# A change to a kernel

A Trainium2 kernel in raw Bass. Each change is traced through the code before it is run; then its result is given, and at the end why.

## The inputs

From the reference program:

~~~python
kernel_name = 'mk_conv_preact_d1_conv_nhwc512_f459be'
_drawn_inputs = setup_inputs
def setup_inputs(seed: int = 0):
    np.random.seed(seed)
    _w = jnp.asarray
    def _rec_inputs():
        import jax
        import jax.numpy as jnp
        _gk = jax.random.key(seed)
        x = -0.000125 + 0.9999 * jax.random.normal(jax.random.fold_in(_gk, 1), (16, 64, 64, 512), jnp.float32)
        return x
    x = _rec_inputs()
    def _L0_conv_setup():
        import jax, jax.numpy as jnp
        import numpy as np
        B, H, W, C = (16, 64, 64, 512)
        C2 = C // 2
        LN_EPS = 0.001
        key = jax.random.key(seed)
        ks = jax.random.split(key, 8)
        s = 0.02
        return {'x': jax.random.normal(ks[0], (B, H, W, C), dtype=jnp.float32), 'ch_wv_w': jax.random.normal(ks[1], (C, C2), dtype=jnp.float32) * s, 'ch_wv_b': jnp.zeros((C2,), jnp.float32), 'ch_wq_w': jax.random.normal(ks[2], (C, 1), dtype=jnp.float32) * s, 'ch_wq_b': jnp.zeros((1,), jnp.float32), 'ch_wz_w': jax.random.normal(ks[3], (C2, C), dtype=jnp.float32) * s, 'ch_wz_b': jnp.zeros((C,), jnp.float32), 'ln_gamma': jnp.ones((C,), jnp.float32), 'ln_beta': jnp.zeros((C,), jnp.float32), 'sp_wv_w': jax.random.normal(ks[4], (C, C2), dtype=jnp.float32) * s, 'sp_wv_b': jnp.zeros((C2,), jnp.float32), 'sp_wq_w': jax.random.normal(ks[5], (C, C2), dtype=jnp.float32) * s, 'sp_wq_b': jnp.zeros((C2,), jnp.float32)}
    _L0_conv_all = _L0_conv_setup()
    _L0_conv_in = {k: v for k, v in _L0_conv_all.items() if k in ('ch_wv_w', 'ch_wv_b', 'ch_wq_w', 'ch_wq_b', 'ch_wz_w', 'ch_wz_b', 'ln_gamma', 'ln_beta', 'sp_wv_w', 'sp_wv_b', 'sp_wq_w', 'sp_wq_b', )}
    del _L0_conv_all
    return {
        "x": x,
        "L0_conv_ch_wv_w": _L0_conv_in["ch_wv_w"],
        "L0_conv_ch_wv_b": _L0_conv_in["ch_wv_b"],
        "L0_conv_ch_wq_w": _L0_conv_in["ch_wq_w"],
        "L0_conv_ch_wq_b": _L0_conv_in["ch_wq_b"],
        "L0_conv_ch_wz_w": _L0_conv_in["ch_wz_w"],
        "L0_conv_ch_wz_b": _L0_conv_in["ch_wz_b"],
        "L0_conv_ln_gamma": _L0_conv_in["ln_gamma"],
        "L0_conv_ln_beta": _L0_conv_in["ln_beta"],
        "L0_conv_sp_wv_w": _L0_conv_in["sp_wv_w"],
        "L0_conv_sp_wv_b": _L0_conv_in["sp_wv_b"],
        "L0_conv_sp_wq_w": _L0_conv_in["sp_wq_w"],
        "L0_conv_sp_wq_b": _L0_conv_in["sp_wq_b"],
    }
def setup_inputs(seed=0):
    import zlib
    import numpy as np
    out = dict(_drawn_inputs(seed))
    spreads = {'L0_conv_ch_wv_b': (0.0, 1.134),
     'L0_conv_ch_wz_b': (0.0, 0.345),
     'L0_conv_ln_gamma': (1.0, 0.6),
     'L0_conv_ln_beta': (0.0, 0.8),
     'L0_conv_sp_wv_b': (0.0, 2.0),
     'L0_conv_sp_wq_b': (0.0, 2.0)}
    factors = {'L0_conv_ch_wv_w': 8.0,
     'L0_conv_ch_wq_w': 8.0,
     'L0_conv_sp_wv_w': 25.089,
     'L0_conv_sp_wq_w': 64.0}
    for name, (base, spread) in spreads.items():
        noise = np.random.default_rng([zlib.crc32(name.encode()), seed]).standard_normal(out[name].shape)
        drawn = base * np.exp(spread * noise) if base else spread * noise
        out[name] = jnp.asarray(drawn.astype(out[name].dtype))
    for name, factor in factors.items():
        out[name] = (out[name] * factor).astype(out[name].dtype)
    return out
~~~

## The kernel

This version passes the check below. Lines that stand in the diff are not repeated here, as marked.

~~~python
from contextlib import ExitStack
import concourse.bass as bass
from concourse import mybir
F32 = mybir.dt.float32
BF16 = mybir.dt.bfloat16
ALU = mybir.AluOpType
ACT = mybir.ActivationFunctionType
AX = mybir.AxisListType
P = 128
IMAGES, TOKENS, C = 16, 64 * 64, 512
TILES = TOKENS // P
J = C // P
D = C // 2
H = D // P
GROUP = 16
CHUNK = 8
# ... lines 17 to 32 stand in the diff
class Image:
    def __init__(self, b, slot, use):
        self.b, self.slot, self.use = b, slot, use
    def at(self, count, n):
        return self.b * count + n
def comes(value):
    return not isinstance(value, int) or value > 0
def image(i, off):
    return Image(i * 2 + off, off % 2, i + off // 2)
def build(nc, x, w, out):
    ctx = ExitStack()
    with ctx:
        def sb(name, shape, dt=F32):
            return ctx.enter_context(nc.sbuf_tensor(name, shape, dt))
        def sem(name):
            return ctx.enter_context(nc.semaphore(name))
        xs = sb("xs", [P, 2, TILES, C])
        stage = sb("stage", [P, 2, CHUNK, C])
        shiftb = sb("shiftb", [P, 4, C])
        q_junk = sb("q_junk", [P, 2, C], BF16)
        t_junk = sb("t_junk", [P, 2, C], BF16)
        partial = sb("partial", [P, C])
# ... lines 55 to 62 stand in the diff
        ones = sb("ones", [P, P])
        block16 = sb("block16", [P, P])
        sel = sb("sel", [P, 4])
        wq_col = sb("wq_col", [P, J])
        bv_col = sb("bv_col", [P, H])
        bz_col = sb("bz_col", [P, J])
        gamma = sb("gamma", [P, J])
        beta = sb("beta", [P, J])
        bv2_col = sb("bv2_col", [P, H])
        bq2_row = sb("bq2_row", [1, D])
        bq = sb("bq", [P, 1])
        bq_part = sb("bq_part", [P, 1])
        stat = sb("stat", [P, 2, 2 * J])
        gstat = sb("gstat", [P, 2, 2 * J])
        m2 = sb("m2", [P, J])
        var = sb("var", [P, J])
        rs = sb("rs", [P, 2, J])
        wqs = sb("wqs", [P, J])
        mwq = sb("mwq", [P, J])
        mwq_sum = sb("mwq_sum", [P, 1])
        qdot = sb("qdot", [P, TILES])
        logit = sb("logit", [P, TILES])
        lmax = sb("lmax", [P, 1])
        one_max = sb("one_max", [1, 1])
        neg_row = sb("neg_row", [1, P])
        neg_max = sb("neg_max", [P, 1])
        prob = sb("prob", [P, TILES])
        mass = sb("mass", [P, 1])
# ... lines 91 to 105 stand in the diff
        zden = sb("zden", [P, J])
        cw = sb("cw", [P, J])
        ucol = sb("ucol", [P, J])
        wcol = sb("wcol", [P, J])
        ycent = sb("ycent", [P, J])
        ymean = sb("ymean", [P, J])
        qrow = sb("qrow", [1, D])
        qmax = sb("qmax", [1, 1])
        arow = sb("arow", [1, D])
        asum = sb("asum", [1, 1])
        ainv = sb("ainv", [1, 1])
        acol = sb("acol", [P, H])
        kcol = sb("kcol", [P, J])
        terms = sb("terms", [P, J])
        vm = sb("vm", [P, 1])
        vm_ab = sb("vm_ab", [P, 1])
        shift = sb("shift", [P, 1])
        tdot = sb("tdot", [P, TILES])
        texp = sb("texp", [P, TILES])
        tden = sb("tden", [P, TILES])
        gate = sb("gate", [P, 2, TILES])
        halves = sb("halves", [P, J])
        def bank(name):
            return ctx.enter_context(nc.psum_tensor(name, [P, C], F32))
        gram_ps = bank("gram_ps")
        sum_ps = bank("sum_ps")
        weighted_ps = bank("weighted_ps")
        wq_ps = bank("wq_ps")
        v_ps = bank("v_ps")
        small = bank("small")
        gain_ps = [bank("gain0"), bank("gain1")]
        ev = {name: sem(name) for name in EVENTS}
        loaded = [[sem(f"loaded_{s}_{k}") for k in range(CHUNKS)] for s in range(2)]
# ... lines 139 to 144 stand in the diff
        t_dotted = sem("t_dotted")
        gate_exp = sem("gate_exp")
        gate_den = sem("gate_den")
        gate_done = sem("gate_done")
# ... lines 149 to 158 stand in the diff
            with engine.Fori(0, (IMAGES - 2) // 2) as i:
                phase(image(i, 0), image(i, 1), image(i, 2))
                phase(image(i, 1), image(i, 2), image(i, 3))
            last = IMAGES - 1
            phase(image(last // 2, 0), image(last // 2, 1), None)
        LAST = image((IMAGES - 1) // 2, 1)
        @block.sync
        def _(sp):
            def load(img, k):
                if not (isinstance(img.b, int) and img.b < 2):
                    sp.wait_ge(scaled, img.at(TILES, CHUNK * (k + 1) - 2 * TILES))
                sp.dma_start(xs[:, img.slot, k * CHUNK:(k + 1) * CHUNK, :],
# ... lines 171 to 177 stand in the diff
                for k in range(CHUNKS):
                    if nxt:
                        load(nxt, k)
                    if prev:
                        store(prev, k)
            for dst, src in ((wq_col, w["ch_wq_w"]), (bv_col, w["ch_wv_b"]), (bz_col, w["ch_wz_b"]),
                             (gamma, w["ln_gamma"]), (beta, w["ln_beta"]), (bv2_col, w["sp_wv_b"]),
                             (bq2_row, w["sp_wq_b"].rearrange("(o d) -> o d", o=1)),
                             (bq, w["ch_wq_b"].rearrange("(o d) -> o d", o=1).to_broadcast([P, 1]))):
# ... lines 187 to 196 stand in the diff
            for s in range(2):
                sp.wait_ge(stored[s], 16 * IMAGES * CHUNKS // 2)
        @block.gpsimd
        def _(pool):
            nc.gpsimd.memset(ident[:], 0.0).then_inc(made, 1)
            nc.gpsimd.memset(ones[:], 1.0).then_inc(made, 1)
            nc.gpsimd.memset(block16[:], 1.0 / GROUP).then_inc(made, 1)
            nc.gpsimd.memset(sel[:, 0:1], 1.0 / (SW * TOKENS)).then_inc(made, 1)
            nc.gpsimd.memset(sel[:, 1:2], 1.0 / SW).then_inc(made, 1)
            nc.gpsimd.memset(neg_row[:], -1.0).then_inc(made, 1)
            nc.gpsimd.memset(halves[:], -0.5).then_inc(made, 1)
            pool.wait_ge(made, 7)
            nc.gpsimd.affine_select(out=ident[:], in_=ident[:], compare_op=ALU.not_equal, fill=1.0, base=0,
                                    pattern=[[-1, P]], channel_multiplier=1).then_inc(made, 1)
            blocks = block16[:].rearrange("p (g e) -> p g e", e=GROUP)
            nc.gpsimd.affine_select(out=blocks, in_=blocks, compare_op=ALU.is_ge, fill=0.0, base=0,
                                    pattern=[[-GROUP, P // GROUP], [0, GROUP]], channel_multiplier=1
                                    ).then_inc(made, 1)
            pool.wait_ge(made, CONSTS)
            nc.gpsimd.affine_select(out=blocks, in_=blocks, compare_op=ALU.is_ge, fill=0.0, base=GROUP - 1,
# ... lines 217 to 229 stand in the diff
            def layer_power(img):
                pool.wait_ge(ev["z_var"], img.b + 1)
# ... lines 232 to 248 stand in the diff
                for t in range(lo, hi):
# ... lines 250 to 258 stand in the diff
                    nc.scalar.activation(gain_ps[t % 2][:], u_row[:, img.slot, :], ACT.Identity, scale=s,
                                         bias=1.0).then_inc(gain_done, 1)
            def gate_exps(img, k):
                act.wait_ge(t_dotted, img.at(TILES, (k + 1) * CHUNK))
                c = slice(k * CHUNK, (k + 1) * CHUNK)
                nc.scalar.activation(texp[:, c], tdot[:, c], ACT.Exp, scale=-1.0, bias=shift[:]
                                     ).then_inc(gate_exp, 1)
            def stats(img):
                act.wait_ge(ev["stat_ps"], img.b + 1)
# ... lines 268 to 314 stand in the diff
            def gram(img, lo, hi):
                for t in range(lo, hi):
                    if t % CHUNK == 0:
                        pe.wait_ge(loaded[img.slot][t // CHUNK], img.use * 16 + 16)
                    if t == 0:
                        if comes(img.at(1, 0)):
                            pe.wait_ge(ev["square_col"], img.at(1, 0))
                        if comes(img.at(1, 0)):
                            pe.wait_ge(ev["sum_copied"], img.at(1, 0))
                    tile = xs[:, img.slot, t, :]
                    s = (t % STRIPS) * SW
                    nc.tensor.matmul(sum_ps[s:s + SW, :], ones[:, 0:SW], tile, start=t < STRIPS,
                                     stop=t >= TILES - STRIPS)
                    for j in range(J):
                        cols = slice(j * P, (j + 1) * P)
                        last = nc.tensor.matmul(gram_ps[:, cols], tile[:, cols], tile[:, cols],
                                                start=t == 0 and j == 0, stop=t == TILES - 1 and j == J - 1,
                                                skip_group_check=True)
                    if t == TILES - 1:
                        last.then_inc(ev["stat_ps"], 1)
            def row(dst, column_diag):
                return nc.tensor.matmul(dst[:], ones[:], column_diag[:].rearrange("p j c -> p (j c)"),
                                        start=True, stop=True)
            def stats(img):
                pe.wait_ge(ev["sum_copied"], img.b + 1)
                for j in range(J):
                    last = nc.tensor.matmul(small[:, j:j + 1], partial[:, j * P:(j + 1) * P], sel[:, 0:1],
                                            start=True, stop=True)
                last.then_inc(ev["stat_group_ps"], 1)
                pe.wait_ge(ev["stat_mean"], img.b + 1)
                pe.wait_ge(ev["square_col"], img.b + 1)
                nc.tensor.matmul(small[:, 8:8 + 2 * J], block16[:], stat[:, img.slot, :], start=True,
                                        stop=True).then_inc(ev["stat_group"], 1)
                pe.wait_ge(ev["mwq_col"], img.b + 1)
                nc.tensor.matmul(small[:, 16:17], ones[:], mwq_sum[:], start=True, stop=True)
                pe.wait_ge(ev["wq_diag"], img.b + 1)
                row(wq_ps, diag).then_inc(ev["wq_row"], 1)
            def softmax(cur):
                pe.wait_ge(ev["logits_max"], cur.b + 1)
                nc.tensor.transpose(small[0:1, P:2 * P], lmax[:], ident[:]).then_inc(ev["max_t"], 1)
                pe.wait_ge(ev["max_one"], cur.b + 1)
                nc.tensor.matmul(small[:, 17:18], neg_row[:], one_max[:], start=True, stop=True).then_inc(ev["max_ps"], 1)
                pe.wait_ge(ev["probs"], cur.b + 1)
                nc.tensor.matmul(small[:, 18:19], ones[:], mass[:], start=True, stop=True).then_inc(ev["mass_ps"], 1)
                for t in range(TILES):
                    s = (t % STRIPS) * SW
                    last = nc.tensor.matmul(weighted_ps[s:s + SW, :], prob[:, t:t + 1].to_broadcast([P, SW]),
                                            xs[:, cur.slot, t, :], start=t < STRIPS, stop=t >= TILES - STRIPS)
                last.then_inc(ev["weighted_ps"], 1)
            def columns(dst, weight, rhs, blocks, depth):
                for o in range(blocks):
                    for i in range(depth):
# ... lines 367 to 388 stand in the diff
                                            stop=j == J - 1)
# ... lines 390 to 395 stand in the diff
                                            start=True, stop=True)
                last.then_inc(ev["a_ps"], 1)
                pe.wait_ge(ev["w_diag"], cur.b + 1)
                pe.wait_ge(ev["u_row"], cur.b + 1)
# ... lines 400 to 405 stand in the diff
                nc.tensor.matmul(small[:, 48:49], ones[:], vm_ab[:], start=True, stop=True
                                 ).then_inc(ev["shift_ps"], 1)
            def phase(prev, cur, nxt):
# ... lines 409 to 424 stand in the diff
            v = nc.vector
            dve.wait_ge(made, CONSTS + 1)
            dve.wait_ge(vectors_in, 16 * 8)
            v.tensor_scalar(bq_part[:], bq[:], 1.0 / P, None, ALU.mult).then_inc(bq_parted, 1)
            dve.wait_ge(bq_parted, 1)
            def dots(img, lo, hi, row_ps, dst, junk, dotted):
                for t in range(lo, hi):
                    if comes(img.at(TILES, t - 1)):
                        dve.wait_ge(dotted, img.at(TILES, t - 1))
                    v.tensor_tensor_reduce(out=junk[:, t % 2, :], in0=xs[:, img.slot, t, :], in1=row_ps[:],
                                           scale=1.0, scalar=0.0, op0=ALU.mult, op1=ALU.add,
                                           accum_out=dst[:, t:t + 1]).then_inc(dotted, 1)
            def q_dots(img, lo, hi):
                dots(img, lo, hi, wq_ps, qdot, q_junk, q_dotted)
            def gate_dots(img, lo, hi):
                dots(img, lo, hi, v_ps, tdot, t_junk, t_dotted)
            def gates(img, k):
                c = slice(k * CHUNK, (k + 1) * CHUNK)
                dve.wait_ge(gate_exp, img.at(CHUNKS, k + 1))
                v.tensor_scalar(tden[:, c], texp[:, c], 1.0, None, ALU.add).then_inc(gate_den, 1)
                dve.wait_ge(gate_den, img.at(CHUNKS, k + 1))
                v.reciprocal(gate[:, img.slot, c], tden[:, c]).then_inc(gate_done, 1)
            def scale(img, lo, hi):
                for t in range(lo, hi):
                    k, r = t // CHUNK, t % CHUNK
                    if r == 0:
                        if comes(img.at(16 * CHUNKS // 2, 16 * (k // 2))):
                            dve.wait_ge(stored[k % 2], img.at(16 * CHUNKS // 2, 16 * (k // 2)))
                    dve.wait_ge(gain_done, img.at(TILES, t + 1))
                    v.tensor_tensor(stage[:, k % 2, r, :], xs[:, img.slot, t, :], gain_ps[t % 2][:],
                                    ALU.mult).then_inc(scaled, 1)
            def diagonal(column, img, name):
                ins = v.tensor_tensor(diag[:], ident[:].unsqueeze(1).to_broadcast([P, J, P]),
                                      column.unsqueeze(2).to_broadcast([P, J, P]), ALU.mult)
                ins.then_inc(ev[name], 1)
            def stats(img, fill):
                dve.wait_ge(ev["stat_ps"], img.b + 1)
                for j in range(J):
                    last = v.tensor_tensor_reduce(out=diag[:, j, :],
                                                  in0=gram_ps[:, j * P:(j + 1) * P], in1=ident[:],
                                                  scale=1.0 / TOKENS, scalar=0.0, op0=ALU.mult, op1=ALU.add,
                                                  accum_out=stat[:, img.slot, J + j:J + j + 1])
                last.then_inc(ev["square_col"], 1)
# ... lines 468 to 474 stand in the diff
                dve.wait_ge(ev["stat_group_sb"], img.b + 1)
                v.tensor_tensor(m2[:], g[:, 0:J], g[:, 0:J], ALU.mult).then_inc(ev["stat_m2"], 1)
                dve.wait_ge(ev["stat_m2"], img.b + 1)
# ... lines 478 to 484 stand in the diff
                diagonal(wqs[:], img, "wq_diag")
# ... lines 486 to 492 stand in the diff
                        scale(prev, lo, hi)
# ... lines 494 to 556 stand in the diff
                v.reciprocal(cw[:], zden[:]).then_inc(ev["cw"], 1)
                dve.wait_ge(ev["cw"], cur.b + 1)
                v.tensor_tensor(ucol[:], cw[:], r, ALU.mult).then_inc(ev["u"], 1)
                dve.wait_ge(ev["u"], cur.b + 1)
                v.tensor_tensor(ymean[:], ycent[:], ucol[:], ALU.mult).then_inc(ev["y_mean"], 1)
# ... lines 562 to 583 stand in the diff
                dve.wait_ge(ev["w_ps"], cur.b + 1)
                diagonal(kcol[:], cur, "v_diag")
                v.tensor_tensor_reduce(out=terms[:], in0=kcol[:], in1=m, scale=1.0, scalar=0.0, op0=ALU.mult,
                                       op1=ALU.add, accum_out=vm[:]).then_inc(ev["shift_a"], 1)
                dve.wait_ge(ev["shift_a"], cur.b + 1)
# ... lines 589 to 595 stand in the diff
                gate_dots(cur, 0, 8)
                gates(cur, 0)
                gate_dots(cur, 8, 16)
                gates(cur, 1)
# ... lines 600 to 627 stand in the diff
    build(nc, w["x"], w, out)
    return run(nc, [arrays], core_ids=[0]).results[0]["out"]
~~~

## The check

Each version is built for the chip and then run in the instruction-level simulator with its race detector on. The run must end, and the outputs must be finite and agree with the reference within bounds. A version can fail by a data race, a semaphore race, a deadlock, NaN or inf, wrong values, a read of memory that it has not written, or a refusal by the build. The simulator fills memory that was never written with NaN and refuses most reads of bytes that still belong to an earlier tile.

## Change 1, to the kernel above

~~~diff
--- before.py
+++ after.py
@@ -17,16 +17,14 @@
 CHUNKS = TILES // CHUNK
 STRIPS = 4
 SW = P // STRIPS
-PAIR = 2
 GN_EPS, LN_EPS = 1e-5, 1e-3
 EVENTS = (
-    "sum_copied", "square_col", "stat_ps", "stat_mean", "stat_group_ps", "stat_group", "stat_group_sb", "stat_m2", "stat_var",
-    "rs", "wq_col", "mwq_col", "wq_diag", "wq_row",
+    "sum_copied", "square_col", "stat_ps", "stat_mean", "stat_group_ps", "stat_group", "stat_group_sb", "stat_m2",
+    "stat_var", "rs", "wq_col", "mwq_col", "wq_diag", "wq_row",
     "logits_max", "max_t", "max_one", "max_ps", "max_neg", "probs",
     "weighted_ps", "mass_ps", "weighted", "mass_inv", "pooled_ps", "pooled_n", "pooled",
-    "v_ps", "v", "z_ps", "z", "z_mean_ps", "z_mean", "z_cent", "z_sq", "z_var_ps", "z_var", "z_rstd",
-    "z_norm", "z_gamma", "z_beta", "z_exp", "z_den", "cw", "u", "w", "y_cent", "y_mean",
-    "q_ps", "q_row", "q_max", "q_exp", "q_inv", "a_ps", "a", "k_ps", "v_col",
+    "z_ps", "z", "z_sq", "z_var_ps", "z_var", "z_rstd", "z_gamma", "z_beta", "z_exp", "z_den", "cw", "u", "w",
+    "y_cent", "y_mean", "q_ps", "q_row", "q_max", "q_exp", "q_inv", "a_ps", "a", "k_ps", "v_col",
     "shift_a", "shift_b", "shift_ps", "shift", "v_diag", "v_row", "u_diag", "u_ps", "u_row", "w_diag", "w_ps",
     "w_row",
 )
@@ -55,8 +53,9 @@
         diag = sb("diag", [P, J, P])
         u_row = sb("u_row", [P, 2, C])
         w_row = sb("w_row", [P, 2, C])
-        wv = sb("wv", [P, J, D])
-        wz = sb("wz", [P, H, C])
+        wvz = sb("wvz", [P, J, C])
+        wvz_sum = sb("wvz_sum", [P, J])
+        wvz_mean = sb("wvz_mean", [P, J])
         wq2 = sb("wq2", [P, J, D])
         wv2t = sb("wv2t", [P, H, C])
         ident = sb("ident", [P, P])
@@ -91,15 +90,14 @@
         inv_mass = sb("inv_mass", [P, 1])
         pool_n = sb("pool_n", [P, J])
         pool_y = sb("pool_y", [P, J])
-        vcol = sb("vcol", [P, H])
-        zcol = sb("zcol", [P, J])
-        zmean = sb("zmean", [P, 1])
+        bvz = sb("bvz", [P, J])
+        bvz_sum = sb("bvz_sum", [P, 1])
+        bvz_mean = sb("bvz_mean", [P, 1])
         zcent = sb("zcent", [P, J])
         zjunk = sb("zjunk", [P, J])
         zsq = sb("zsq", [P, 1])
         zvar = sb("zvar", [P, 1])
         zrstd = sb("zrstd", [P, 1])
-        znorm = sb("znorm", [P, J])
         zgam = sb("zgam", [P, J])
         zbet = sb("zbet", [P, J])
         zexp = sb("zexp", [P, J])
@@ -139,6 +137,13 @@
         stored = [sem(f"stored_{s}") for s in range(2)]
         vectors_in = sem("vectors_in")
         weights_in = sem("weights_in")
+        spatial_in = sem("spatial_in")
+        product_ps = sem("product_ps")
+        product_sum = sem("product_sum")
+        product_mean = sem("product_mean")
+        product = sem("product")
+        bias_ps = sem("bias_ps")
+        bias = sem("bias")
         bq_parted = sem("bq_parted")
         made = sem("made")
         q_dotted = sem("q_dotted")
@@ -149,10 +154,11 @@
         gain_done = sem("gain_done")
         scaled = sem("scaled")
         added = sem("added")
-        PAIRS = TILES // PAIR
         CONSTS = 9
         xv = x.rearrange("b h w c -> b (h w) c").rearrange("b (p t) c -> b p t c", p=P)
         ov = out.rearrange("b h w c -> b (h w) c").rearrange("b (p t) c -> b p t c", p=P)
+        wv_t = stage[:, 0, 0:H, :]
+        wz = stage[:, 0, H:2 * H, :]
         block = ctx.enter_context(nc.Block())
         def phases(engine, phase):
             phase(None, image(0, 0), image(0, 1))
@@ -171,7 +177,7 @@
                              xv[bass.ds(img.b, 1), :, k * CHUNK:(k + 1) * CHUNK, :].rearrange("o p t c -> (o p) t c")
                              ).then_inc(loaded[img.slot][k], 16)
             def store(img, k):
-                sp.wait_ge(added, img.at(PAIRS, (k + 1) * CHUNK // PAIR))
+                sp.wait_ge(added, img.at(TILES, (k + 1) * CHUNK))
                 sp.dma_start(ov[bass.ds(img.b, 1), :, k * CHUNK:(k + 1) * CHUNK, :].rearrange("o p t c -> (o p) t c"),
                              stage[:, k % 2, :, :]).then_inc(stored[k % 2], 16)
             def phase(prev, cur, nxt):
@@ -187,10 +193,10 @@
                 sp.dma_start(dst[:], src).then_inc(vectors_in, 16)
             for k in range(CHUNKS):
                 load(image(0, 0), k)
-            sp.dma_start(wv[:], w["ch_wv_w"].rearrange("(j p) d -> p j d", p=P)).then_inc(weights_in, 16)
-            sp.dma_start(wz[:], w["ch_wz_w"].rearrange("(h p) c -> p h c", p=P)).then_inc(weights_in, 16)
-            sp.dma_start(wq2[:], w["sp_wq_w"].rearrange("(j p) d -> p j d", p=P)).then_inc(weights_in, 16)
-            sp.dma_start(wv2t[:], w["sp_wv_w_t"].rearrange("(h p) c -> p h c", p=P)).then_inc(weights_in, 16)
+            sp.dma_start(wv_t, w["ch_wv_w_t"].rearrange("(h p) c -> p h c", p=P)).then_inc(weights_in, 16)
+            sp.dma_start(wz, w["ch_wz_w"].rearrange("(h p) c -> p h c", p=P)).then_inc(weights_in, 16)
+            sp.dma_start(wq2[:], w["sp_wq_w"].rearrange("(j p) d -> p j d", p=P)).then_inc(spatial_in, 16)
+            sp.dma_start(wv2t[:], w["sp_wv_w_t"].rearrange("(h p) c -> p h c", p=P)).then_inc(spatial_in, 16)
             phases(sp, phase)
             for k in range(CHUNKS):
                 store(LAST, k)
@@ -217,13 +223,11 @@
                                     pattern=[[GROUP, P // GROUP], [0, GROUP]], channel_multiplier=-1
                                     ).then_inc(made, 1)
             def add(img, lo, hi):
-                for q in range(lo // PAIR, hi // PAIR):
-                    t = q * PAIR
-                    pool.wait_ge(scaled, img.at(TILES, t + PAIR))
-                    pool.wait_ge(gain_done, img.at(TILES, t + PAIR))
-                    k, r, s = t // CHUNK, t % CHUNK, t % 4
-                    dst = stage[:, k % 2, r:r + PAIR, :]
-                    nc.gpsimd.tensor_tensor(dst, dst, shiftb[:, s:s + PAIR, :], ALU.add).then_inc(added, 1)
+                for t in range(lo, hi):
+                    pool.wait_ge(scaled, img.at(TILES, t + 1))
+                    pool.wait_ge(gain_done, img.at(TILES, t + 1))
+                    dst = stage[:, t // CHUNK % 2, t % CHUNK, :]
+                    nc.gpsimd.tensor_tensor(dst, dst, shiftb[:, t % 4, :], ALU.add).then_inc(added, 1)
             def group_power(img):
                 pool.wait_ge(ev["stat_var"], img.b + 1)
                 nc.gpsimd.tensor_tensor(rs[:, img.slot, :], var[:], halves[:], ALU.pow).then_inc(ev["rs"], 1)
@@ -232,17 +236,17 @@
                 nc.gpsimd.tensor_tensor(zrstd[:], zvar[:], halves[:, 0:1], ALU.pow).then_inc(ev["z_rstd"], 1)
             def phase(prev, cur, nxt):
                 if prev:
-                    add(prev, 16, 26)
+                    add(prev, 11, 22)
                 layer_power(cur)
                 if prev:
-                    add(prev, 26, 32)
-                add(cur, 0, 10)
+                    add(prev, 22, 32)
+                add(cur, 0, 7)
                 if nxt:
                     group_power(nxt)
-                add(cur, 10, 16)
+                add(cur, 7, 11)
             group_power(image(0, 0))
             phases(pool, phase)
-            add(LAST, 16, 32)
+            add(LAST, 11, 32)
         @block.scalar
         def _(act):
             def gains(img, lo, hi):
@@ -250,9 +254,8 @@
                     s = gate[:, img.slot, t:t + 1]
                     if t % CHUNK == 0:
                         act.wait_ge(gate_done, img.at(CHUNKS, t // CHUNK + 1))
-                    if t % PAIR == 0:
-                        if comes(img.at(PAIRS, t // PAIR - 1)):
-                            act.wait_ge(added, img.at(PAIRS, t // PAIR - 1))
+                    if comes(img.at(TILES, t - 3)):
+                        act.wait_ge(added, img.at(TILES, t - 3))
                     nc.scalar.activation(shiftb[:, t % 4, :], w_row[:, img.slot, :], ACT.Copy, scale=s)
                     if comes(img.at(TILES, t - 1)):
                         act.wait_ge(scaled, img.at(TILES, t - 1))
@@ -268,47 +271,48 @@
                 nc.scalar.activation(partial[:], sum_ps[:], ACT.Copy).then_inc(ev["sum_copied"], 1)
             def phase(prev, cur, nxt):
                 if prev:
-                    gains(prev, 16, 18)
+                    gains(prev, 11, 15)
                 act.wait_ge(ev["max_neg"], cur.b + 1)
                 nc.scalar.activation(prob[:], logit[:], ACT.Exp, bias=neg_max[:], accum_out=mass[:]
                                      ).then_inc(ev["probs"], 1)
                 if prev:
+                    gains(prev, 15, 16)
                     gate_exps(prev, 3)
-                    gains(prev, 18, 22)
+                    gains(prev, 16, 21)
                 act.wait_ge(ev["weighted_ps"], cur.b + 1)
                 nc.scalar.activation(partial[:], weighted_ps[:], ACT.Copy).then_inc(ev["weighted"], 1)
                 if prev:
-                    gains(prev, 22, 27)
+                    gains(prev, 21, 25)
                 act.wait_ge(ev["z_beta"], cur.b + 1)
                 nc.scalar.activation(zexp[:], zbet[:], ACT.Exp, scale=-1.0).then_inc(ev["z_exp"], 1)
                 if prev:
-                    gains(prev, 27, 28)
-                act.wait_ge(ev["u_ps"], cur.b + 1)
-                nc.scalar.activation(u_row[:, cur.slot, :], weighted_ps[:], ACT.Copy).then_inc(ev["u_row"], 1)
+                    gains(prev, 25, 27)
                 act.wait_ge(ev["q_max"], cur.b + 1)
                 nc.scalar.activation(arow[:], qrow[:], ACT.Exp, bias=qmax[:], accum_out=asum[:]
                                      ).then_inc(ev["q_exp"], 1)
-                if prev:
-                    gains(prev, 28, 30)
+                act.wait_ge(ev["u_ps"], cur.b + 1)
+                nc.scalar.activation(u_row[:, cur.slot, :], weighted_ps[:], ACT.Copy).then_inc(ev["u_row"], 1)
+                if prev:
+                    gains(prev, 27, 29)
                 act.wait_ge(ev["w_ps"], cur.b + 1)
                 nc.scalar.activation(w_row[:, cur.slot, :], weighted_ps[:], ACT.Copy).then_inc(ev["w_row"], 1)
                 if prev:
-                    gains(prev, 30, 32)
+                    gains(prev, 29, 32)
                 act.wait_ge(ev["shift"], cur.b + 1)
                 gate_exps(cur, 0)
                 gains(cur, 0, 2)
                 gate_exps(cur, 1)
                 gains(cur, 2, 4)
                 gate_exps(cur, 2)
-                gains(cur, 4, 10)
+                gains(cur, 4, 7)
                 if nxt:
                     stats(nxt)
-                gains(cur, 10, 16)
+                gains(cur, 7, 11)
             stats(image(0, 0))
             phases(act, phase)
-            gains(LAST, 16, 18)
+            gains(LAST, 11, 15)
             gate_exps(LAST, 3)
-            gains(LAST, 18, 32)
+            gains(LAST, 15, 32)
         @block.tensor
         def _(pe):
             pe.wait_ge(made, CONSTS + 1)
@@ -367,22 +371,22 @@
                         last = nc.tensor.matmul(dst[:, o:o + 1], weight[:, i, o * P:(o + 1) * P], rhs[:, i:i + 1],
                                                 start=i == 0, stop=i == depth - 1)
                 return last
-            def channel(cur):
+            def channel(cur, fill):
                 pe.wait_ge(ev["weighted"], cur.b + 1)
                 pe.wait_ge(ev["mass_inv"], cur.b + 1)
                 for j in range(J):
                     last = nc.tensor.matmul(small[:, 20 + j:21 + j], partial[:, j * P:(j + 1) * P],
                                             sel[:, 1:2], start=True, stop=True)
                 last.then_inc(ev["pooled_ps"], 1)
+                fill(8, 9)
                 pe.wait_ge(ev["pooled"], cur.b + 1)
-                columns(small[:, 24:24 + H], wv, pool_y, H, J).then_inc(ev["v_ps"], 1)
-                pe.wait_ge(ev["v"], cur.b + 1)
-                columns(small[:, 28:28 + J], wz, vcol, J, H).then_inc(ev["z_ps"], 1)
-                pe.wait_ge(ev["z"], cur.b + 1)
-                nc.tensor.matmul(small[:, 32:32 + J], ones[:], zcol[:], start=True, stop=True).then_inc(ev["z_mean_ps"], 1)
+                columns(small[:, 28:28 + J], wvz, pool_y, J, J).then_inc(ev["z_ps"], 1)
+                fill(9, 10)
                 pe.wait_ge(ev["z_sq"], cur.b + 1)
-                nc.tensor.matmul(small[:, 36:37], ones[:], zsq[:], start=True, stop=True).then_inc(ev["z_var_ps"], 1)
-            def spatial(cur):
+                nc.tensor.matmul(small[:, 36:37], ones[:], zsq[:], start=True, stop=True
+                                 ).then_inc(ev["z_var_ps"], 1)
+                fill(10, 12)
+            def spatial(cur, fill):
                 pe.wait_ge(ev["y_mean"], cur.b + 1)
                 for j in range(J):
                     last = nc.tensor.matmul(small[0:1, D:2 * D], ymean[:, j:j + 1], wq2[:, j, :], start=j == 0,
@@ -390,6 +394,7 @@
                 last.then_inc(ev["q_ps"], 1)
                 pe.wait_ge(ev["u_diag"], cur.b + 1)
                 row(weighted_ps, diag).then_inc(ev["u_ps"], 1)
+                fill(12, 13)
                 pe.wait_ge(ev["q_inv"], cur.b + 1)
                 for h in range(H):
                     last = nc.tensor.matmul(small[:, 40 + h:41 + h], arow[:, h * P:(h + 1) * P], ainv[:],
@@ -400,6 +405,7 @@
                 row(weighted_ps, diag).then_inc(ev["w_ps"], 1)
                 pe.wait_ge(ev["a"], cur.b + 1)
                 columns(small[:, 44:44 + J], wv2t, acol, J, H).then_inc(ev["k_ps"], 1)
+                fill(13, 14)
                 pe.wait_ge(ev["v_diag"], cur.b + 1)
                 row(v_ps, diag).then_inc(ev["v_row"], 1)
                 pe.wait_ge(ev["shift_b"], cur.b + 1)
@@ -409,16 +415,28 @@
                 def fill(lo, hi):
                     if nxt:
                         gram(nxt, lo, hi)
-                fill(0, 16)
+                fill(0, 8)
                 softmax(cur)
-                channel(cur)
-                spatial(cur)
-                fill(16, TILES)
+                channel(cur, fill)
+                spatial(cur, fill)
+                fill(14, TILES)
                 if nxt:
                     stats(nxt)
             gram(image(0, 0), 0, TILES)
             stats(image(0, 0))
-            pe.wait_ge(weights_in, 16 * 4)
+            pe.wait_ge(weights_in, 16 * 2)
+            pe.wait_ge(vectors_in, 16 * 8)
+            for j in range(J):
+                if j >= 2:
+                    pe.wait_ge(product, j - 1)
+                for h in range(H):
+                    last = nc.tensor.matmul(gain_ps[j % 2][:], wv_t[:, h, j * P:(j + 1) * P], wz[:, h, :],
+                                            start=h == 0, stop=h == H - 1)
+                last.then_inc(product_ps, 1)
+            columns(small[:, 52:52 + J], wz, bv_col, J, H).then_inc(bias_ps, 1)
+            pe.wait_ge(bias, 2)
+            nc.tensor.matmul(small[:, 56:57], ones[:], bvz_sum[:], start=True, stop=True).then_inc(bias_ps, 1)
+            pe.wait_ge(spatial_in, 16 * 2)
             phases(pe, phase)
         @block.vector
         def _(dve):
@@ -468,7 +486,7 @@
                 dve.wait_ge(ev["square_col"], img.b + 1)
                 dve.wait_ge(ev["stat_group_ps"], img.b + 1)
                 v.tensor_copy(stat[:, img.slot, 0:J], small[:, 0:J]).then_inc(ev["stat_mean"], 1)
-                fill(10, 11)
+                fill(6, 7)
                 dve.wait_ge(ev["stat_group"], img.b + 1)
                 g = gstat[:, img.slot, :]
                 v.tensor_copy(g, small[:, 8:8 + 2 * J]).then_inc(ev["stat_group_sb"], 1)
@@ -478,7 +496,7 @@
                 v.scalar_tensor_tensor(out=var[:], in0=g[:, J:2 * J], scalar=GN_EPS, in1=m2[:], op0=ALU.add,
                                             op1=ALU.subtract).then_inc(ev["stat_var"], 1)
                 dve.wait_ge(ev["stat_var"], img.b + 1)
-                fill(11, 13)
+                fill(7, 8)
                 dve.wait_ge(ev["rs"], img.b + 1)
                 v.tensor_tensor(wqs[:], wq_col[:], rs[:, img.slot, :], ALU.mult).then_inc(ev["wq_col"], 1)
                 dve.wait_ge(ev["wq_col"], img.b + 1)
@@ -486,7 +504,7 @@
                 v.tensor_tensor_reduce(out=mwq[:], in0=g[:, 0:J], in1=wqs[:], scale=-1.0, scalar=bq_part[:],
                                        op0=ALU.mult, op1=ALU.add, accum_out=mwq_sum[:]
                                        ).then_inc(ev["mwq_col"], 1)
-                fill(13, 16)
+                fill(8, 11)
             def phase(prev, cur, nxt):
                 def fill_prev(lo, hi):
                     if prev:
@@ -494,63 +512,54 @@
                 m = gstat[:, cur.slot, 0:J]
                 r = rs[:, cur.slot, :]
                 dve.wait_ge(ev["wq_row"], cur.b + 1)
-                q_dots(cur, 0, TILES)
+                q_dots(cur, 0, 8)
+                fill_prev(11, 12)
+                q_dots(cur, 8, 16)
+                fill_prev(12, 13)
+                q_dots(cur, 16, TILES)
                 dve.wait_ge(q_dotted, cur.at(TILES, TILES))
                 v.tensor_scalar(logit[:], qdot[:], small[:, 16:17], None, ALU.add, ALU.max,
                                      accum_out=lmax[:]).then_inc(ev["logits_max"], 1)
                 dve.wait_ge(ev["logits_max"], cur.b + 1)
-                if prev:
-                    gate_dots(prev, 24, 26)
+                fill_prev(13, 14)
+                if prev:
+                    gate_dots(prev, 24, 25)
                 dve.wait_ge(ev["max_t"], cur.b + 1)
                 v.tensor_reduce(one_max[:], small[0:1, P:2 * P], AX.X, ALU.max).then_inc(ev["max_one"], 1)
                 if prev:
-                    gate_dots(prev, 26, 27)
+                    gate_dots(prev, 25, 26)
                 dve.wait_ge(ev["max_ps"], cur.b + 1)
                 v.tensor_copy(neg_max[:], small[:, 17:18]).then_inc(ev["max_neg"], 1)
                 if prev:
-                    gate_dots(prev, 27, 32)
+                    gate_dots(prev, 26, 32)
                 dve.wait_ge(ev["mass_ps"], cur.b + 1)
                 v.reciprocal(inv_mass[:], small[:, 18:19]).then_inc(ev["mass_inv"], 1)
+                fill_prev(14, 16)
                 if prev:
                     gates(prev, 3)
-                fill_prev(16, 22)
+                fill_prev(16, 21)
                 dve.wait_ge(ev["pooled_ps"], cur.b + 1)
                 dve.wait_ge(ev["mass_inv"], cur.b + 1)
                 v.scalar_tensor_tensor(out=pool_n[:], in0=small[:, 20:20 + J], scalar=inv_mass[:], in1=m,
-                                            op0=ALU.mult, op1=ALU.subtract).then_inc(ev["pooled_n"], 1)
+                                       op0=ALU.mult, op1=ALU.subtract).then_inc(ev["pooled_n"], 1)
                 dve.wait_ge(ev["pooled_n"], cur.b + 1)
                 v.tensor_tensor(pool_y[:], pool_n[:], r, ALU.mult).then_inc(ev["pooled"], 1)
-                dve.wait_ge(ev["pooled"], cur.b + 1)
-                fill_prev(22, 23)
-                dve.wait_ge(ev["v_ps"], cur.b + 1)
-                v.tensor_tensor(vcol[:], small[:, 24:24 + H], bv_col[:], ALU.add).then_inc(ev["v"], 1)
-                fill_prev(23, 24)
+                v.tensor_tensor(ycent[:], stat[:, cur.slot, 0:J], m, ALU.subtract).then_inc(ev["y_cent"], 1)
+                fill_prev(21, 24)
                 dve.wait_ge(ev["z_ps"], cur.b + 1)
-                v.tensor_tensor(zcol[:], small[:, 28:28 + J], bz_col[:], ALU.add).then_inc(ev["z"], 1)
+                v.tensor_tensor(zcent[:], small[:, 28:28 + J], bvz[:], ALU.add).then_inc(ev["z"], 1)
                 dve.wait_ge(ev["z"], cur.b + 1)
-                fill_prev(24, 25)
-                dve.wait_ge(ev["z_mean_ps"], cur.b + 1)
-                v.tensor_reduce(zmean[:], small[:, 32:32 + J], AX.X, ALU.add).then_inc(ev["z_mean"], 1)
-                dve.wait_ge(ev["z_mean"], cur.b + 1)
-                v.scalar_tensor_tensor(out=zcent[:], in0=zmean[:].to_broadcast([P, J]), scalar=-1.0 / C,
-                                            in1=zcol[:], op0=ALU.mult, op1=ALU.add).then_inc(ev["z_cent"], 1)
-                dve.wait_ge(ev["z_cent"], cur.b + 1)
                 v.tensor_tensor_reduce(out=zjunk[:], in0=zcent[:], in1=zcent[:], scale=1.0 / C, scalar=0.0,
                                        op0=ALU.mult, op1=ALU.add, accum_out=zsq[:]).then_inc(ev["z_sq"], 1)
-                fill_prev(25, 26)
+                v.tensor_tensor(zgam[:], zcent[:], gamma[:], ALU.mult).then_inc(ev["z_gamma"], 1)
+                fill_prev(24, 25)
                 dve.wait_ge(ev["z_var_ps"], cur.b + 1)
                 v.tensor_scalar(zvar[:], small[:, 36:37], LN_EPS, None, ALU.add).then_inc(ev["z_var"], 1)
-                dve.wait_ge(ev["z_var"], cur.b + 1)
-                fill_prev(26, 27)
+                fill_prev(25, 26)
+                dve.wait_ge(ev["z_gamma"], cur.b + 1)
                 dve.wait_ge(ev["z_rstd"], cur.b + 1)
-                v.tensor_scalar(znorm[:], zcent[:], zrstd[:], None, ALU.mult).then_inc(ev["z_norm"], 1)
-                dve.wait_ge(ev["z_norm"], cur.b + 1)
-                v.tensor_tensor(zgam[:], znorm[:], gamma[:], ALU.mult).then_inc(ev["z_gamma"], 1)
-                dve.wait_ge(ev["z_gamma"], cur.b + 1)
-                v.tensor_tensor(zbet[:], zgam[:], beta[:], ALU.add).then_inc(ev["z_beta"], 1)
-                dve.wait_ge(ev["z_beta"], cur.b + 1)
-                v.tensor_tensor(ycent[:], stat[:, cur.slot, 0:J], m, ALU.subtract).then_inc(ev["y_cent"], 1)
-                dve.wait_ge(ev["y_cent"], cur.b + 1)
+                v.scalar_tensor_tensor(out=zbet[:], in0=zgam[:], scalar=zrstd[:], in1=beta[:], op0=ALU.mult,
+                                       op1=ALU.add).then_inc(ev["z_beta"], 1)
                 dve.wait_ge(ev["z_exp"], cur.b + 1)
                 v.tensor_scalar(zden[:], zexp[:], 1.0, None, ALU.add).then_inc(ev["z_den"], 1)
                 dve.wait_ge(ev["z_den"], cur.b + 1)
@@ -562,22 +571,20 @@
                 diagonal(ucol[:], cur, "u_diag")
                 v.scalar_tensor_tensor(out=wcol[:], in0=ucol[:], scalar=-1.0, in1=m, op0=ALU.mult,
                                        op1=ALU.mult).then_inc(ev["w"], 1)
-                fill_prev(27, 28)
+                fill_prev(26, 27)
                 dve.wait_ge(ev["q_ps"], cur.b + 1)
                 v.tensor_tensor(qrow[:], small[0:1, D:2 * D], bq2_row[:], ALU.add).then_inc(ev["q_row"], 1)
                 dve.wait_ge(ev["q_row"], cur.b + 1)
                 v.tensor_reduce(qmax[:], qrow[:], AX.X, ALU.max, negate=True).then_inc(ev["q_max"], 1)
+                dve.wait_ge(ev["q_exp"], cur.b + 1)
+                v.reciprocal(ainv[:], asum[:]).then_inc(ev["q_inv"], 1)
                 dve.wait_ge(ev["w"], cur.b + 1)
                 dve.wait_ge(ev["u_ps"], cur.b + 1)
                 diagonal(wcol[:], cur, "w_diag")
-                fill_prev(28, 29)
-                dve.wait_ge(ev["q_exp"], cur.b + 1)
-                v.reciprocal(ainv[:], asum[:]).then_inc(ev["q_inv"], 1)
-                fill_prev(29, 30)
                 dve.wait_ge(ev["a_ps"], cur.b + 1)
                 v.tensor_copy(acol[:], small[:, 40:40 + H]).then_inc(ev["a"], 1)
                 dve.wait_ge(ev["a"], cur.b + 1)
-                fill_prev(30, 31)
+                fill_prev(27, 30)
                 dve.wait_ge(ev["k_ps"], cur.b + 1)
                 v.tensor_tensor(kcol[:], small[:, 44:44 + J], ucol[:], ALU.mult).then_inc(ev["v_col"], 1)
                 dve.wait_ge(ev["v_col"], cur.b + 1)
@@ -589,7 +596,7 @@
                 v.tensor_tensor_reduce(out=terms[:, 0:H], in0=acol[:], in1=bv2_col[:], scale=-1.0, scalar=vm[:],
                                        op0=ALU.mult, op1=ALU.add, accum_out=vm_ab[:]
                                        ).then_inc(ev["shift_b"], 1)
-                fill_prev(31, 32)
+                fill_prev(30, 32)
                 dve.wait_ge(ev["shift_ps"], cur.b + 1)
                 v.tensor_copy(shift[:], small[:, 48:49]).then_inc(ev["shift"], 1)
                 dve.wait_ge(ev["v_row"], cur.b + 1)
@@ -600,28 +607,48 @@
                 scale(cur, 0, 4)
                 gate_dots(cur, 16, 24)
                 gates(cur, 2)
-                scale(cur, 4, 10)
+                scale(cur, 4, 6)
                 if nxt:
                     stats(nxt, lambda lo, hi: scale(cur, lo, hi))
                 else:
-                    scale(cur, 10, 16)
+                    scale(cur, 6, 11)
             stats(image(0, 0), lambda lo, hi: None)
+            for j in range(J):
+                dve.wait_ge(product_ps, j + 1)
+                v.tensor_reduce(wvz_sum[:, j:j + 1], gain_ps[j % 2][:], AX.X, ALU.add).then_inc(product_sum, 1)
+                dve.wait_ge(product_sum, j + 1)
+                v.tensor_scalar(wvz_mean[:, j:j + 1], wvz_sum[:, j:j + 1], 1.0 / C, None, ALU.mult
+                                ).then_inc(product_mean, 1)
+                dve.wait_ge(product_mean, j + 1)
+                v.tensor_scalar(wvz[:, j, :], gain_ps[j % 2][:], wvz_mean[:, j:j + 1], None, ALU.subtract
+                                ).then_inc(product, 1)
+            dve.wait_ge(bias_ps, 1)
+            v.tensor_tensor(bvz[:], small[:, 52:52 + J], bz_col[:], ALU.add).then_inc(bias, 1)
+            dve.wait_ge(bias, 1)
+            v.tensor_reduce(bvz_sum[:], bvz[:], AX.X, ALU.add).then_inc(bias, 1)
+            dve.wait_ge(bias_ps, 2)
+            v.tensor_scalar(bvz_mean[:], small[:, 56:57], 1.0 / C, None, ALU.mult).then_inc(bias, 1)
+            dve.wait_ge(bias, 3)
+            v.tensor_scalar(bvz[:], bvz[:], bvz_mean[:], None, ALU.subtract).then_inc(bias, 1)
+            dve.wait_ge(bias, 4)
             phases(dve, phase)
+            scale(LAST, 11, 13)
             gate_dots(LAST, 24, 32)
             gates(LAST, 3)
-            scale(LAST, 16, 32)
+            scale(LAST, 13, 32)
 def kernel(**inputs):
     import numpy as np
     import concourse.bacc as bacc
     from concourse.bass_utils import run_bass_kernel_spmd as run
     nc = bacc.Bacc("TRN2", target_bir_lowering=False, num_devices=1)
     arrays = {"x": np.ascontiguousarray(inputs["x"])}
-    for name in ("ch_wv_w", "ch_wv_b", "ch_wq_w", "ch_wq_b", "ch_wz_w", "ch_wz_b", "ln_gamma", "ln_beta",
+    for name in ("ch_wv_b", "ch_wq_w", "ch_wq_b", "ch_wz_w", "ch_wz_b", "ln_gamma", "ln_beta",
                  "sp_wv_b", "sp_wq_w", "sp_wq_b"):
         arrays[name] = np.ascontiguousarray(inputs[f"L0_conv_{name}"])
     for name in ("ch_wq_w", "ch_wv_b", "ch_wz_b", "ln_gamma", "ln_beta", "sp_wv_b"):
         arrays[name] = np.ascontiguousarray(np.transpose(np.reshape(arrays[name], (-1, P))))
-    arrays["sp_wv_w_t"] = np.ascontiguousarray(np.transpose(inputs["L0_conv_sp_wv_w"]))
+    for name in ("ch_wv_w", "sp_wv_w"):
+        arrays[f"{name}_t"] = np.ascontiguousarray(np.transpose(inputs[f"L0_conv_{name}"]))
     w = {name: nc.dram_tensor(name, a.shape, mybir.dt.from_np(a.dtype), kind="ExternalInput").ap()
          for name, a in arrays.items()}
     out = nc.dram_tensor("out", arrays["x"].shape, F32, kind="ExternalOutput").ap()
~~~

### Trace

1. Hunks in order.
 - Constants: `PAIR` goes. `EVENTS` loses v_ps, v, z_mean_ps, z_mean, z_cent, z_norm.
 - Buffers: `wv`, `wz` become `wvz`, `wvz_sum`, `wvz_mean`. `vcol`, `zcol`, `zmean`, `znorm` become `bvz`, `bvz_sum`, `bvz_mean`.
 - Semaphores: seven new ones. `wv_t` and `wz` become views of `stage[:, 0, 0:4, :]`.
 - SP: stores wait on `added` per tile; the weight loads split into `weights_in` and `spatial_in`.
 - Pool: `add` goes per tile, with split points 11/22/32 and 7/11.
 - ACT: `gains` waits on `added` t-3; the segments move; q_exp goes ahead of u_row.
 - PE: gram fills are threaded through `channel` and `spatial`; a preamble forms the product in `gain_ps` and the bias in `small`.
 - DVE: fills move, the z chain is shortened, q_inv moves, and a preamble reduces and centres the product.
 - Host: `ch_wv_w` is passed transposed.

2. Space. Large buffers in bytes per partition: xs 131072, stage 32768, shiftb 8192, junks 4096, partial 2048, diag 2048, u_row and w_row 8192, wvz 8192, wq2 and wv2t 8192, three [P,P] constants 1536. That is 206336. The four rows neg_row, bq2_row, qrow, arow add 3584; the six TILES vectors 768; gate 256; total 210944. stat, gstat and rs add 160. Fifty small tensors, even at 32 bytes each, add 1600. The sum is 212704, under the limit of about 212,800. Semaphores: six removed, seven added, about a hundred in all, below the 256 on the core, of which some are reserved.

3. Is the algebra of the folded product right? `wv_t[:, h, j*P:(j+1)*P]` has D on partitions and input channels as columns; `wz[:, h, :]` has D on partitions. `gain_ps[j % 2]` therefore holds input block j by output channel. Subtracting its row mean over 512 columns centres the outputs. `columns(small[:, 28:28 + J], wvz, pool_y, J, J)` contracts input channels. `bvz` is wz^T bv + bz minus its mean, formed by a ones matmul over row sums. `zbet` = zgam * zrstd + beta equals the old chain. Values agree.

4. Preamble order. PE block j=2 reuses gain0 after `pe.wait_ge(product, j - 1)` = 1, and j=3 reuses gain1 after 2; `product` increments at the last DVE read of the bank. Meanwhile DVE reads the other bank. PE writes `small[:, 52:56]` only after product 2, which follows DVE's `small` reads in stats. DVE reads it after bias_ps 1, and PE writes column 56 after bias 2. Column 16 keeps its data, since a start flag clears bits and not bytes, as the Trainium skill's PSUM page states. Each group in `small` finishes before the next starts, so no partial sum is lost.

5. Does scaling overwrite weights in `stage` still being read? DVE passes `product_ps` 4 and `bias_ps` 1 before `phases`, and these follow PE's last reads of `wv_t` and `wz`. PE waited for weights_in 32, both loads, and vectors_in 128. Ordered.

6. Ring checks. Tile t writes `shiftb[:, t % 4, :]`, last used by tile t-4, whose add brings `added` to t-3; the wait asks for exactly that. `gain_ps[t % 2]` was last read by tile t-2, and scaled t-1 covers it.

7. Removed waits. `ycent` loses its own wait before `ymean`, but the later `zcent` on the same queue is waited for through `ev["z"]`; the PSUM page calls the VectorE queue strict FIFO. `zbet` waits on z_gamma and z_rstd. `pool_y` is read by PE behind `pooled`.

8. First phase, prev None: no fills of prev. ACT does `gains(cur, 0, 2)`, (2,4), (4,7), stats(nxt), (7,11), so gain_done ends at 11. DVE scales 0-4, 4-6, then 6, 7 and 8-10 inside stats. Tile 6 needs gain_done 7, available before ACT stats. This phase ends.

9. Second phase, prev = image 0, cur = image 1. ACT `gains(prev, 11, 15)` gives up to 15. DVE scales 11, 12, 13. After probs, `gains(prev, 15, 16)` gives 16. DVE runs gate_dots to 32, so `gate_exps(prev, 3)` passes. DVE scales 14 and 15, performs gates 3, then scales 16-20 against `gains(prev, 16, 21)`. Tile 16 needs stored[0] at 16, from SP `store(prev, 0)`. scaled 16 lets `load(nxt, 1)` go, so PE `fill(8, 9)` has chunk 1. Through here everything moves.

10. ACT copies weighted_ps and runs `gains(prev, 21, 25)`, tiles 21 to 24, leaving gain_done at 25. Tile 24 needs added 21; Pool's `add(prev, 11, 22)` supplies it ahead of `layer_power`. ACT then stands at `act.wait_ge(ev["z_beta"], cur.b + 1)`; tiles 25 and 26 come only afterwards, in `gains(prev, 25, 27)`.

11. DVE in the same stretch: pool_y, `fill_prev(21, 24)`, z_ps, zcent, zsq, zgam, then `fill_prev(24, 25)`, which needs gain_done 25 and has it. Then z_var, then `fill_prev(25, 26)`. Inside `scale`, tile 25 executes `dve.wait_ge(gain_done, img.at(TILES, t + 1))`, value 26. Who can supply 26? Only the gain activation for tile 25, behind ACT's z_beta wait. And z_beta? It is incremented by the `zbet` instruction, behind `fill_prev(25, 26)` on DVE. The cycle is closed: DVE needs ACT's tile 25, ACT needs DVE's zbet.

12. Could a count already be higher? gain_done rises once per tile, and image 0 has exactly tiles 0-24 done, 25. Before the change the pair was `gains(prev, 22, 27)` against `fill_prev(26, 27)`, tile 26 needing 27, which was met. The new ACT segment stops one tile short of the new DVE fill.

13. Remaining places. `fill_prev(26, 27)` pairs with gains to 27; q_exp before u_row is fed by q_max; `fill_prev(27, 30)` has tiles 27 and 28 before w_ps and tile 29 after, with w_diag already issued. These would move.

14. Weighing: the cycle of step 11 is certain on every schedule, in the first phase that has a prev. No race or bad value was found ahead of it. The forecast is a deadlock between the vector and scalar queues.

Verdict before the run: it deadlocks (chance of passing: 3 in 100).

### Result

The version deadlocked.

~~~text
DeadlockException: Deadlock detected!
simulate(): machine quiescent with 43 timeline(s) still parked — deadlock:
  core 0 I-2225: parked on SemWait { wait: SyncWait { sync_type: semaphore, id: 141, ant_name: Some("y_mean"), wait_mode: sem_ge_reg, wait_value: None, wait_reg: Some("PE_tmp_2096") }, receive_overhead_ns: 29 }
  core 0 I-3265: parked on SemWait { wait: SyncWait { sync_type: semaphore, id: 189, ant_name: Some("gain_done"), wait_mode: sem_ge_reg, wait_value: None, wait_reg: Some("DVE_tmp_3181") }, receive_overhead_ns: 7 }
  core 0 I-382: parked on SemWait { wait: SyncWait { sync_type: semaphore, id: 190, ant_name: Some("scaled"), wait_mode: sem_ge_reg, wait_value: None, wait_reg: Some("Pool_tmp_379") }, receive_overhead_ns: 8 }
[cut]
~~~

## Trying a fix

Step 11 found it: the vector queue's wait on `gain_done` (id 189, I-3265) is tile 25 of `fill_prev(25, 26)`, ahead of `zbet`. Tensor's `y_mean` (141) and Pool's `scaled` (190) waits likely follow from it. Tile 25's gain must precede the `z_beta` wait.

~~~diff
--- before.py
+++ after.py
@@ -283,9 +283,9 @@
                 nc.scalar.activation(partial[:], weighted_ps[:], ACT.Copy).then_inc(ev["weighted"], 1)
                 if prev:
-                    gains(prev, 21, 25)
+                    gains(prev, 21, 26)
                 act.wait_ge(ev["z_beta"], cur.b + 1)
                 nc.scalar.activation(zexp[:], zbet[:], ACT.Exp, scale=-1.0).then_inc(ev["z_exp"], 1)
                 if prev:
-                    gains(prev, 25, 27)
+                    gains(prev, 26, 27)
                 act.wait_ge(ev["q_max"], cur.b + 1)
                 nc.scalar.activation(arow[:], qrow[:], ACT.Exp, bias=qmax[:], accum_out=asum[:]
~~~

Tile 25's gain needs `added` 22, which Pool's `add(prev, 11, 22)` gives before `layer_power`, and `scaled` 24, which `fill_prev(21, 24)` gives. So `gain_done` reaches 26 before `z_beta` is waited for. Tile 26 still finds its counts afterwards, and each tile is gained once. No buffer grows. Later segments recount without a cycle; the remaining risk is a race or a numerical fault that the deadlock hid. Chance of passing: 88 in 100.

The patched version passed the check.

The run confirms that the cycle is gone and that no fault hid behind it in the simulator; the patched version was not run on a chip. The patch cures the fault. It gives up only having tile 25's gain issued behind the `z_beta` wait. "Tile 25's gain must precede the `z_beta` wait" is too strong: moving `fill_prev(25, 26)` below the `zbet` instruction would also break the cycle, but no run tested that.

## Why change 1 failed

The deciding rule comes from the code: the increment that a wait needs must not lie behind that same wait in a chain of in-order queues. Before the change, `gains(prev, 22, 27)` stood ahead of ACT's `z_beta` wait and covered the last fill ahead of `zbet`, tile 26. A chip would hang too, since the Trainium skill's page on debugging hangs lists unsatisfiable semaphore waits as a cause.

The trace in hindsight. The forecast was right. Step 11 decided it, with step 10 supplying `gain_done` at 25 and step 12 ruling out a higher count.

Recounted: the space sum of 212704 bytes against about 212,800, in which the fifty small tensors are an allowance, six semaphores removed and seven added, and the pre-change pair `gains(prev, 22, 27)` against `fill_prev(26, 27)`.

Step 7 leans on queue order for `ycent`. FIFO start order alone is not data visibility, but the intervening instructions and the awaited `z` lie between it and `ymean`.

The pass of the patched version settles for the simulator the doubts on space, algebra, preamble order and the stage overlay. The trace named no second fault.

To carry over. When filler work is split again between two in-order queues, list for each cross-engine wait the highest tile the producer has issued before it and the highest tile the consumer needs before it posts the event; the first must not be smaller.
